# A change to a kernel

A Trainium2 kernel in Tile. Each change is traced through the code before it is run; then its result is given, and at the end why.

## The inputs

From the reference program:

~~~python
kernel_name = 'mk_seq_preln_d1_jaxref_r8_dd3721'
_drawn_inputs = setup_inputs
def setup_inputs(seed: int=0):
    np.random.seed(seed)
    _w = jnp.asarray
    def _L0_attn_setup():
        import jax, jax.numpy as jnp
        import numpy as np
        B, L, D_IN, D_OUT, H, WIN = (1, 256, 128, 128, 16, 64)
        D_H = D_OUT // H
        key = jax.random.key(seed)
        ks = jax.random.split(key, 5)
        s = 0.02
        return {'x': jax.random.normal(ks[0], (B, L, D_IN), dtype=jnp.float32), 'Wq': jax.random.normal(ks[1], (D_IN, D_OUT), dtype=jnp.float32) * s, 'Wk': jax.random.normal(ks[2], (D_IN, D_OUT), dtype=jnp.float32) * s, 'Wv': jax.random.normal(ks[3], (D_IN, D_OUT), dtype=jnp.float32) * s, 'Wo': jax.random.normal(ks[4], (D_OUT, D_IN), dtype=jnp.float32) * s}
    _L0_attn_in = _L0_attn_setup()
    def _L0_ffn_setup():
        import jax, jax.numpy as jnp
        import numpy as np
        TOP_K = 2
        CAPACITY_FACTOR = 1.0
        key = jax.random.key(seed)
        ks = jax.random.split(key, 4)
        sl, bs, hs, ffn, E = (256, 8, 128, 512, 8)
        x = jax.random.normal(ks[0], (sl, bs, hs), dtype=jnp.float32)
        w_router = jax.random.normal(ks[1], (hs, E), dtype=jnp.float32) * 0.02
        w1 = jax.random.normal(ks[2], (E, hs, ffn), dtype=jnp.float32) * 0.02
        w2 = jax.random.normal(ks[3], (E, ffn, hs), dtype=jnp.float32) * 0.02
        bias = jnp.zeros((1, 1, hs), dtype=jnp.float32)
        return {'x': x, 'w_router': w_router, 'w1': w1, 'w2': w2, 'bias': bias}
    _L0_ffn_in = _L0_ffn_setup()
    _d = {'L0_attn_x': _L0_attn_in['x'], 'L0_attn_Wq': _L0_attn_in['Wq'], 'L0_attn_Wk': _L0_attn_in['Wk'], 'L0_attn_Wv': _L0_attn_in['Wv'], 'L0_attn_Wo': _L0_attn_in['Wo'], 'L0_ffn_w_router': _L0_ffn_in['w_router'], 'L0_ffn_w1': _L0_ffn_in['w1'], 'L0_ffn_w2': _L0_ffn_in['w2'], 'L0_ffn_bias': _L0_ffn_in['bias']}
    _x0 = _d['L0_attn_x']
    _d['L0_attn_x'] = jax.random.normal(jax.random.fold_in(jax.random.key(seed), 1), (8, 1024, 128), dtype=_x0.dtype)
    del _x0
    return _d
def setup_inputs(seed=0):
    import zlib
    import numpy as np
    out = dict(_drawn_inputs(seed))
    spreads = {'L0_ffn_bias': (0.0, 0.1)}
    factors = {'L0_attn_Wq': 8.0,
     'L0_attn_Wk': 8.0,
     'L0_attn_Wv': 8.0,
     'L0_attn_Wo': 7.971,
     'L0_ffn_w_router': 5.303,
     'L0_ffn_w1': 4.756,
     'L0_ffn_w2': 4.689}
    for name, (base, spread) in spreads.items():
        noise = np.random.default_rng([zlib.crc32(name.encode()), seed]).standard_normal(out[name].shape)
        drawn = base * np.exp(spread * noise) if base else spread * noise
        out[name] = jnp.asarray(drawn.astype(out[name].dtype))
    for name, factor in factors.items():
        out[name] = (out[name] * factor).astype(out[name].dtype)
    return out
~~~

## The kernel

This version passes the check below. Parts that the changes do not touch are left out, as marked.

~~~python
from contextlib import ExitStack
import concourse.bass as bass
import concourse.tile as tile
from concourse import mybir
from concourse.masks import make_identity
from concourse._compat import with_exitstack
F32 = mybir.dt.float32
BF16 = mybir.dt.bfloat16
I32 = mybir.dt.int32
AF = mybir.ActivationFunctionType
ALU = mybir.AluOpType
AX = mybir.AxisListType
PSUM = bass.MemoryType.PSUM
DRAM = bass.MemoryType.DRAM
P = 128
D = 128
H = 16
DH = D // H
WIN = 64
E = 8
TOP_K = 2
FFN = 512
W = D + 4
EPS = 1e-5
NEG = -1.0e30
NQ = 4
PE_, DVE_, ACT_, POOL_ = (
    mybir.EngineType.PE, mybir.EngineType.DVE, mybir.EngineType.Activation,
    mybir.EngineType.Pool,
)
def bc(ap, n):
    return ap.unsqueeze(2).to_broadcast([ap.shape[0], ap.shape[1], n])
def bc_mid(ap, n):
    return ap.unsqueeze(1).to_broadcast([ap.shape[0], n, ap.shape[1]])
def run(steps, n=None):
    while n is None or n > 0:
        if next(steps, steps) is steps:
            break
        n = None if n is None else n - 1
# ... lines 40 to 53 left out
):
    nc = tc.nc
    B, L, _ = x.shape
    NJ = L // P
    NT = B * NJ
    T = B * L
    CAP = TOP_K * T // E
    NSLOT = E * CAP
    NS = CAP // P
    NW = 2 * NJ
    LP = L + WIN
    HALF = L // 2
    KB = WIN + 32
    SCALE = DH ** -0.5
    const = ctx.enter_context(tc.tile_pool(name="const", bufs=1))
    big = ctx.enter_context(tc.tile_pool(name="big", bufs=1))
    wpool = ctx.enter_context(tc.tile_pool(name="wpool", bufs=2))
    dram = ctx.enter_context(tc.tile_pool(name="dram", bufs=1, space=DRAM))
    xb = dram.tile([NSLOT, W], F32, tag="xb", name="xb")
    acc = dram.tile([T + CAP, D], F32, tag="acc", name="acc")
    def apart(put, group):
        tc.declare_no_dep(put.ins, group=group, reason="no two of them write one row")
        tc.add_to_no_dep_group(group, put.ins)
    def load_w(e):
        w1_sb = wpool.tile([P, FFN], F32, tag="w1", name=f"w1_{e}")
        w2_sb = wpool.tile([P, FFN // P, D], F32, tag="w2", name=f"w2_{e}")
        nc.sync.dma_start(out=w1_sb, in_=w1[e])
        nc.sync.dma_start(out=w2_sb, in_=w2[e].rearrange("(c p) d -> p c d", p=P))
        return w1_sb, w2_sb
    ident = const.tile([P, P], F32, tag="ident", name="ident")
    with ExitStack() as ph:
        c1 = ph.enter_context(tc.tile_pool(name="c1", bufs=1))
        xr = ph.enter_context(tc.tile_pool(name="xr", bufs=5))
        a1 = ph.enter_context(tc.tile_pool(name="a1", bufs=1))
        a2 = ph.enter_context(tc.tile_pool(name="a2", bufs=2))
        a3 = ph.enter_context(tc.tile_pool(name="a3", bufs=3))
        ps_u = ph.enter_context(tc.tile_pool(name="ps_u", bufs=3, space=PSUM))
        ps_t = ph.enter_context(tc.tile_pool(name="ps_t", bufs=2, space=PSUM))
        ph.enter_context(tc.manual_schedule(engines={PE_, DVE_, ACT_, POOL_}))
        xrow = {}
        def load_x(b):
            if b < B:
                xrow[b] = xr.tile([P, NJ, D], F32, tag="x", name=f"x_{b}")
                x_b = x[b].rearrange("(j p) d -> p j d", p=P)
                for half in (slice(0, 4), slice(4, 8)) if b == 0 else (slice(0, 8),):
                    nc.sync.dma_start(out=xrow[b][:, half], in_=x_b[:, half])
        load_x(0)
        wq_in = c1.tile([P, D], F32, tag="wqi", name="wq_in")
        wk_in = c1.tile([P, D], F32, tag="wki", name="wk_in")
        wv_sb = c1.tile([P, D], F32, tag="wv", name="wv_sb")
        wo_sb = c1.tile([P, D], F32, tag="wo", name="wo_sb")
        wr_sb = c1.tile([P, E], F32, tag="wr", name="wr_sb")
        bias_sb = c1.tile([P, D], F32, tag="bias", name="bias_sb")
# ... lines 107 to 114 left out
        m32 = c1.tile([32, 4 * P + 2 * KB], F32, tag="m32", name="m32")
# ... lines 116 to 119 left out
        nc.gpsimd.memset(m32, 0.0)
        def select(t, cmp, base, pattern, mult):
            nc.gpsimd.affine_select(
                out=t, in_=t, compare_op=cmp, fill=NEG, base=base,
                pattern=pattern, channel_multiplier=mult,
            )
# ... lines 126 to 132 left out
        i32s = c1.tile([P, 32], F32, tag="i32s", name="i32s")
# ... lines 134 to 136 left out
        i32 = c1.tile([P, 8, 32], BF16, tag="i32", name="i32")
        nc.vector.tensor_copy(i32, bc_mid(i32s, 8))
        i32f = c1.tile([32, 4, 32], F32, tag="i32f", name="i32f")
        nc.vector.tensor_copy(i32f, bc_mid(i32s[0:32], 4))
        selr = c1.tile([P, 4], F32, tag="selr", name="selr")
        nc.vector.tensor_tensor(selr, i32s[:, 0:4], i32s[:, 4:8], ALU.add)
        nc.vector.tensor_tensor(selr, selr, i32s[:, 8:12], ALU.add)
        sel = c1.tile([P, 4, P], BF16, tag="sel", name="sel")
        nc.vector.tensor_scalar(sel, bc(selr, P), -1.0, None, ALU.mult)
        ident_b = c1.tile([P, P], BF16, tag="identb", name="ident_b")
        nc.vector.tensor_copy(ident_b, ident)
        padq = c1.tile([P, 4, 32], BF16, tag="padq", name="padq")
        nc.vector.tensor_copy(padq, bc(i32s[:, 0:4], 32))
        ms = c1.tile([P, 4, KB], BF16, tag="ms", name="ms")
        mt = c1.tile([P, 2, 2, P], BF16, tag="mt", name="mt")
        padk = c1.tile([P, 4, KB], BF16, tag="padk", name="padk")
        def masks():
            pmk = ps_u.tile([P, 2, 512], F32, tag="u", name="pmk")
# ... lines 155 to 165 left out
        wq_sb = c1.tile([P, D], F32, tag="wq", name="wq_sb")
        wk_sb = c1.tile([P, D], F32, tag="wk", name="wk_sb")
        for t_sb, t_in in ((wq_sb, wq_in), (wk_sb, wk_in)):
            nc.scalar.copy(
                t_sb.rearrange("p (g d r) -> p g d r", g=NQ, r=4),
                t_in.rearrange("p (g r d) -> p g d r", g=NQ, r=4),
            )
        lt = c1.tile([P, P], F32, tag="lt", name="lt")
        ones = c1.tile([P, P], F32, tag="ones", name="ones")
        rev = c1.tile([P, E], F32, tag="rev", name="rev")
        first_slot = c1.tile([P, E], F32, tag="fs", name="first_slot")
        tok = c1.tile([P, NT], F32, tag="tok", name="tok")
        zeros = c1.tile([P, NS, W], F32, tag="zeros", name="zeros")
        cnt = [
            c1.tile([P, NJ + 1, E], F32, tag=f"cnt{i}", name=f"cnt{i}") for i in range(2)
        ]
        last_cnt = None
        def late_constants():
            nc.gpsimd.memset(lt, 1.0)
            nc.gpsimd.affine_select(
                out=lt, in_=lt, compare_op=ALU.is_gt, fill=0.0, base=0,
                pattern=[[1, P]], channel_multiplier=-1,
            )
            nc.gpsimd.memset(ones, 1.0)
            for e in range(E):
                nc.gpsimd.memset(rev[:, e : e + 1], float(E - e))
                nc.gpsimd.memset(first_slot[:, e : e + 1], float(e * CAP))
            tok_i = c1.tile([P, NT], I32, tag="toki", name="tok_i")
            nc.gpsimd.iota(tok_i, pattern=[[P, NT]], base=0, channel_multiplier=1)
            nc.gpsimd.tensor_copy(tok, tok_i)
            nc.gpsimd.memset(zeros, 0.0)
            slot_i = c1.tile([P, NS], I32, tag="sloti", name="slot_i")
            nc.gpsimd.iota(slot_i, pattern=[[1, NS]], base=T, channel_multiplier=NS)
            nc.gpsimd.tensor_copy(zeros[:, :, W - 1], slot_i)
            nc.gpsimd.memset(cnt[1][:, NJ, :], 0.0)
        def clear_xb(e):
            nc.scalar.dma_start(
                out=xb[e * CAP : (e + 1) * CAP, :].rearrange("(p n) d -> p n d", p=P), in_=zeros
            )
        kt_b, kbd_b, qbd_b, xnt_b, mx_b = [], [], [], [], []
        for i in range(2):
            xnt_b.append(a1.tile([P, LP], F32, tag=f"xnt{i}", name=f"xnt{i}"))
            kt_b.append(a1.tile([P, LP], F32, tag=f"kt{i}", name=f"kt{i}"))
            kbd_b.append(a1.tile([P, 4, HALF + WIN], F32, tag=f"kbd{i}", name=f"kbd{i}"))
            qbd_b.append(a1.tile([P, 4, HALF], F32, tag=f"qbd{i}", name=f"qbd{i}"))
            mx_b.append(a1.tile([P, 4, 32], BF16, tag=f"mx{i}", name=f"mx{i}"))
            nc.gpsimd.memset(xnt_b[i][:, 0:WIN], 0.0)
            nc.gpsimd.memset(kt_b[i][:, 0:WIN], 0.0)
        vbd_b = [
            a1.tile([P, 4, NQ, 4, 32], F32, tag=f"vbd{k}", name=f"vbd{k}") for k in range(4)
        ]
        obd = a1.tile([P, 4, 32], F32, tag="obd", name="obd")
        nc.gpsimd.memset(obd, 0.0)
        for r in range(4):
            nc.gpsimd.memset(obd[:, r, DH * r : DH * (r + 1)], 1.0)
        def constant_parts(i):
            nc.gpsimd.memset(kbd_b[i], 0.0)
            nc.gpsimd.memset(qbd_b[i], 0.0)
            nc.gpsimd.memset(mx_b[i], 0.0)
            nc.gpsimd.memset(vbd_b[2 * i], 0.0)
            nc.gpsimd.memset(vbd_b[2 * i + 1], 0.0)
        def inv_sqrt(v, name, on):
            y = a2.tile(list(v.shape), F32, tag=f"ln_y{v.shape[1]}", name=f"y_{name}")
            t = a2.tile(list(v.shape), F32, tag=f"ln_t{v.shape[1]}", name=f"t_{name}")
            yi = y.bitcast(I32)
            nc.vector.tensor_scalar(yi, v.bitcast(I32), 1, None, ALU.logical_shift_right)
            nc.vector.tensor_scalar(yi, yi, -1, 0x5F3759DF, ALU.mult, ALU.add)
            on.tensor_scalar(v, v, -0.5, None, ALU.mult)
            for i in range(3):
                on.tensor_tensor(t, y, y, ALU.mult)
                on.tensor_tensor(t, t, v, ALU.mult)
                if on is nc.vector:
                    on.scalar_tensor_tensor(
                        v if i == 2 else y, t, 1.5, y, op0=ALU.add, op1=ALU.mult
                    )
                else:
                    on.tensor_scalar(t, t, 1.5, None, ALU.add)
                    on.tensor_tensor(v if i == 2 else y, t, y, ALU.mult)
        def layernorm(src, dst, name, own="", rows_on=nc.gpsimd):
            n = src.shape[1]
            s = a2.tile([P, n], F32, tag="ln_s" + own, name=f"s_{name}")
            nc.vector.tensor_reduce(out=s, in_=src, axis=AX.X, op=ALU.add)
            nc.vector.tensor_scalar(s, s, 1.0 / D, None, ALU.mult)
            rows_on.tensor_tensor(dst, src, bc(s, D), ALU.subtract)
            yield
            sq = a1.tile([P, D], F32, tag="ln_sq", name=f"sq_{name}")
            r = a2.tile([P, n], F32, tag="ln_r" + own, name=f"r_{name}")
            for j in range(n):
                nc.scalar.activation(sq, dst[:, j], AF.Square, accum_out=r[:, j : j + 1])
            yield
            nc.vector.tensor_scalar(r, r, 1.0 / D, EPS, ALU.mult, ALU.add)
            inv_sqrt(r, name, rows_on)
            rows_on.tensor_tensor(dst, dst, bc(r, D), ALU.mult)
        def transpose_tiles(src, dst, name):
            n = src.shape[1]
            pt = ps_t.tile([P, 4, P], F32, tag="pt", name=f"tp_{name}")
            for k in range(n):
                nc.tensor.transpose(pt[:, k, :], src[:, k, :], ident)
            nc.vector.tensor_copy(dst, pt[:, 0:n].rearrange("p k t -> p (k t)"))
        xns, qts, units, ctxs = {}, {}, {}, {}
        def normalise(b):
            xn = xns[b] = a2.tile([P, NJ, D], F32, tag="xn", name=f"xn_{b}")
            yield from layernorm(xrow[b], xn, f"a{b}")
            yield
        def normalise_half(b, i):
            if i == 0:
                xns[b] = a2.tile([P, NJ, D], F32, tag="xn", name=f"xn_{b}")
            half = slice(4 * i, 4 * i + 4)
            yield from layernorm(
                xrow[b][:, half], xns[b][:, half], f"a{b}_{i}", f"_{4 * i}", nc.vector
            )
            yield
        def turn(b, i):
            transpose_tiles(
                xns[b][:, 4 * i : 4 * i + 4],
                xnt_b[b % 2][:, WIN + i * HALF : WIN + (i + 1) * HALF], f"x{b}_{i}",
            )
        def queries_keys(b, i):
            if i == 0:
                qts[b] = a2.tile([P, L], F32, tag="qt", name=f"qt_{b}")
            xnt, qt, kt = xnt_b[b % 2], qts[b], kt_b[b % 2]
            cols = slice(i * HALF, (i + 1) * HALF)
            pcols = slice(WIN + i * HALF, WIN + (i + 1) * HALF)
            pq = ps_t.tile([P, 512], F32, tag="pt", name=f"pq_{b}_{i}")
            nc.tensor.matmul(pq, lhsT=wq_sb, rhs=xnt[:, pcols], start=True, stop=True)
            nc.vector.tensor_scalar(qt[:, cols], pq, SCALE, None, ALU.mult)
            pk = ps_t.tile([P, 512], F32, tag="pt", name=f"pk_{b}_{i}")
            nc.tensor.matmul(pk, lhsT=wk_sb, rhs=xnt[:, pcols], start=True, stop=True)
            nc.vector.tensor_copy(kt[:, pcols], pk)
        def diagonal(vbd):
            return bass.AP(
                tensor=vbd.tensor, offset=vbd.offset,
                ap=[list(vbd.ap[0]), list(vbd.ap[1]), [32 + DH, 4], [1, DH]],
            )
        def values(b, i):
            xnt = xnt_b[b % 2]
            pv = ps_t.tile([P, 4, D], F32, tag="pt", name=f"pv_{b}_{i}")
            for k in range(4):
                w0 = (4 * i + k) * 64
                nc.tensor.matmul(
                    pv[:, k, :], lhsT=xnt[:, w0 : w0 + P], rhs=wv_sb, start=True, stop=True
                )
            vbd = vbd_b[i].rearrange("p k g r c -> p (k g) (r c)")
            nc.scalar.copy(
                diagonal(vbd), pv.rearrange("p k (g r d) -> p (k g) r d", g=NQ, r=4)
            )
        def steps_of(*calls):
            for call, *args in calls:
                call(*args)
                yield
        def prepare(b):
            return steps_of(
                (turn, b, 0), (turn, b, 1), (queries_keys, b, 0), (queries_keys, b, 1),
                *((values, b, i) for i in range(4)),
            )
        def spread(b, i):
            qt, kt, qbd, kbd = qts[b], kt_b[b % 2], qbd_b[i], kbd_b[i]
            for r in range(4):
                nc.sync.dma_start(
                    out=qbd[r::4, r, :], in_=qt[r::4, i * HALF : (i + 1) * HALF]
                )
                nc.sync.dma_start(
                    out=kbd[r::4, r, :], in_=kt[r::4, i * HALF : (i + 1) * HALF + WIN]
                )
        def quad(g):
            return slice(32 * g, 32 * (g + 1))
        def scores(b, j):
            c0 = (j % 4) * P
            qt, kbd, mxs = qts[b], kbd_b[j // 4], mx_b[j % 2]
            mx = a2.tile([P, NQ, 4], F32, tag="mx", name=f"mx_{b}_{j}")
            for u in range(2):
                units[u] = ps_u.tile([P, 2, 512], F32, tag="u", name=f"s_{b}_{j}_{u}")
            def place(g, qs):
                return units[g // 2][qs, g % 2, 0 : 4 * KB].rearrange("p (r k) -> p r k", r=4)
            for g in range(NQ):
                nc.tensor.matmul(
                    place(g, slice(0, P)),
                    lhsT=i32[quad(g), 0:4, :].rearrange("p n q -> p (n q)"), rhs=ms[quad(g)],
                    start=True, stop=False, skip_group_check=True, tile_position=(32 * g, 0),
                )
            if j == 0:
                for g in range(NQ):
                    nc.tensor.matmul(
                        place(g, slice(0, P)),
                        lhsT=padq[quad(g)].rearrange("p n q -> p (n q)"), rhs=padk[quad(g)],
                        start=False, stop=False, skip_group_check=True,
                        tile_position=(32 * g, 0),
                    )
            for blk in range(4):
                for g in range(NQ):
                    q0 = j * P + 32 * blk
                    nc.tensor.matmul(
                        place(g, slice(32 * blk, 32 * (blk + 1))),
                        lhsT=qt[quad(g), q0 : q0 + 32],
                        rhs=kbd[quad(g), :, c0 + 32 * blk : c0 + 32 * blk + KB],
                        start=False, stop=True, skip_group_check=True,
                        tile_position=(32 * g, 32 * blk),
                    )
            for u in range(2):
                nc.vector.tensor_reduce(
                    out=mx[:, 2 * u : 2 * u + 2, :],
                    in_=units[u][:, :, 0 : 4 * KB].rearrange("p g (r k) -> p g r k", r=4),
                    axis=AX.X, op=ALU.max,
                )
            hi, mid, lo = (mxs[:, :, 4 * k : 4 * k + 4] for k in range(3))
            rest = a2.tile([P, NQ, 4], F32, tag="mxr", name=f"mxr_{b}_{j}")
            nc.vector.tensor_copy(hi, mx)
            nc.vector.tensor_tensor(rest, mx, hi, ALU.subtract)
            nc.vector.tensor_copy(mid, rest)
            nc.vector.tensor_tensor(lo, rest, mid, ALU.subtract)
        def turn_max(b, j):
            pm = ps_t.tile([P, P], BF16, tag="pt", name=f"pm_{b}_{j}")
            nc.tensor.transpose(pm, mx_b[j % 2].rearrange("p g c -> p (g c)"), ident_b)
            mxt = a2.tile([P, 2, 64], BF16, tag="mxt", name=f"mxt_{b}_{j}")
            nc.scalar.copy(mxt.rearrange("p w q -> p (w q)"), pm)
            return mxt
        def probs(b, j, mxt):
            kt, qbd = kt_b[b % 2], qbd_b[j // 4]
            pr = a2.tile([P, NQ, 2, 4, 64], F32, tag="pr", name=f"pr_{b}_{j}")
            for u in range(2):
                units[u] = ps_u.tile([P, 2, 2, 4, 64], F32, tag="u", name=f"t_{b}_{j}_{u}")
            for hq in range(2):
                for g in range(NQ):
                    to = units[g // 2][:, g % 2, :, :, 32 * hq : 32 * (hq + 1)]
                    if j:
                        nc.tensor.matmul(
                            to, lhsT=mt[quad(g), 0, hq, :],
                            rhs=i32[quad(g)].rearrange("p (w r) q -> p w r q", w=2),
                            start=hq == 0, stop=False, skip_group_check=True,
                            tile_position=(32 * g, 0),
                        )
                        continue
                    for w in range(2):
                        nc.tensor.matmul(
                            to[:, w], lhsT=mt[quad(g), 1 - w, hq, :], rhs=i32[quad(g), 0:4],
                            start=hq == 0 and w == 0, stop=False, skip_group_check=True,
                            tile_position=(32 * g, 0),
                        )
            for w in range(2):
                q0 = j * P + 64 * w
                c0 = q0 % HALF
                for g in range(NQ):
                    nc.tensor.matmul(
                        units[g // 2][:, g % 2, w], lhsT=kt[quad(g), q0 : q0 + P],
                        rhs=qbd[quad(g), :, c0 : c0 + 64],
                        start=False, stop=False, skip_group_check=True,
                        tile_position=(32 * g, 0),
                    )
            for r in range(4):
                for g in range(NQ):
                    nc.tensor.matmul(
                        units[g // 2][:, g % 2, :, r, :], lhsT=sel[quad(g), r, :],
                        rhs=mxt[quad(g)], start=False, stop=True, skip_group_check=True,
                        tile_position=(32 * g, 0),
                    )
            for u in range(2):
                nc.scalar.activation(pr[:, 2 * u : 2 * u + 2], units[u], AF.Exp)
            return pr
        def attend(b, j, pr, ctT):
            vbd = vbd_b[j // 2]
            av = ps_t.tile([P, 2, P], F32, tag="pt", name=f"av_{b}_{j}")
            for w in range(2):
                for i in range(2):
                    for r in range(4):
                        for g in range(NQ):
                            nc.tensor.matmul(
                                av[quad(g), i, 64 * w : 64 * (w + 1)],
                                lhsT=obd[:, r, :] if i else vbd[:, 2 * (j % 2) + w, g, r, :],
                                rhs=pr[:, g, w, r, :], start=r == 0, stop=r == 3,
                                skip_group_check=True, tile_position=(0, 32 * g),
                            )
            rd = a3.tile([P, P], F32, tag="rd", name=f"rd_{b}_{j}")
            nc.vector.reciprocal(rd, av[:, 1])
            nc.vector.tensor_tensor(ctT[:, j * P : (j + 1) * P], av[:, 0], rd, ALU.mult)
        pieces = [0]
        def finish(b, j0, j1, last=False):
            nonlocal last_cnt
            n, name = j1 - j0, f"{b}_{j0}"
            fours = [(i, min(4, n - i)) for i in range(0, n, 4)]
            ctT, rows = ctxs[b][:, j0 * P : j1 * P], xrow[b][:, j0:j1]
            tiles = slice(b * NJ + j0, b * NJ + j1)
            own = "" if n == NJ else f"_{j0}"
            def tall(tag):
                return a1.tile([P, n * P], F32, tag=tag + own, name=f"{tag}_{name}")
            def small(tag, *shape, dtype=F32):
                pool = a1 if own else a2
                return pool.tile([P, n, *shape], dtype, tag=tag + own, name=f"{tag}_{name}")
            for i, m in fours:
                po = ps_t.tile([P, 4, D], F32, tag="pt", name=f"po_{name}_{i}")
                for k in range(m):
                    nc.tensor.matmul(
                        po[:, k, :], lhsT=ctT[:, (i + k) * P : (i + k + 1) * P],
                        rhs=wo_sb, start=True, stop=True,
                    )
                nc.vector.tensor_tensor(rows[:, i : i + m], po[:, 0:m], rows[:, i : i + m], ALU.add)
                yield
            xe2 = small("xn2", W)
            xn2 = xe2[:, :, 0:D]
            yield from layernorm(rows, xn2, f"f{name}", own, nc.vector if last else nc.gpsimd)
            nc.gpsimd.tensor_copy(xe2[:, :, D + 3], tok[:, tiles])
            yield
            xT2 = tall("xT2")
            for i, m in fours:
                transpose_tiles(xn2[:, i : i + m], xT2[:, i * P : (i + m) * P], f"r{name}_{i}")
                yield
            def keep():
                t0 = b * L + j0 * P
                nc.sync.dma_start(
                    out=acc[t0 : t0 + n * P, :].rearrange("(j p) d -> p j d", p=P), in_=rows
                )
            if not last:
                nc.gpsimd.tensor_tensor(rows, rows, bc_mid(bias_sb, n), ALU.add)
                keep()
            plg = ps_t.tile([P, NJ, E], F32, tag="pt", name=f"plg_{name}")[:, 0:n]
            for j in range(n):
                nc.tensor.matmul(
                    plg[:, j, :], lhsT=xT2[:, j * P : (j + 1) * P], rhs=wr_sb,
                    start=True, stop=True,
                )
            lmx = small("lmx")
            nc.vector.tensor_reduce(out=lmx, in_=plg, axis=AX.X, op=ALU.max)
            pe = small("pe", E)
            nc.vector.tensor_tensor(pe, plg, bc(lmx, E), ALU.subtract)
            nc.scalar.activation(pe, pe, AF.Exp)
            yield
            lsum = small("lsum")
            nc.vector.tensor_reduce(out=lsum, in_=pe, axis=AX.X, op=ALU.add)
            nc.vector.reciprocal(lsum, lsum)
            nc.vector.tensor_tensor(pe, pe, bc(lsum, E), ALU.mult)
            hot = []
            for k in range(TOP_K):
                top = xe2[:, :, D + k]
                nc.vector.tensor_reduce(out=top, in_=pe, axis=AX.X, op=ALU.max)
                rk = small(f"rk{k}", E)
                nc.vector.tensor_tensor(rk, pe, bc(top, E), ALU.is_equal)
# ... lines 501 to 517 left out
            pc = ps_t.tile([P, 2, NJ * E], F32, tag="pt", name=f"pc_{name}")
# ... lines 519 to 579 left out
        rest = normalise_half(0, 1)
        run(rest, 1)
        behind = [
            (rest, iter((2,))),
            (
                steps_of(
                    (turn, 0, 1), (queries_keys, 0, 1), (spread, 0, 1),
                    *((values, 0, i) for i in (1, 2, 3)),
                ),
                iter((0, 3, 1, 1, 1)),
            ),
            (normalise(1), iter((0, 0, 1, 1, 1))),
        ]
        todo = None
        for i, (b, j) in enumerate(tiles):
            end = b == B - 1
            if j == 0:
                ctxs[b] = a2.tile([P, L], F32, tag="ctx", name=f"ctx_{b}")
                load_x(b + 3)
                spread(b, 1) if b else None
                if not end:
                    pace = (0, 1, 1, 2, 1, 1, 0, 1, 0, 1) if b else (0, 0, 0, 0, 2, 2, 1, 1, 1, 1)
                    behind.append((prepare(b + 1), iter(pace)))
                if b + 2 < B:
                    behind.append((normalise(b + 2), iter((0, 0, 0, 0, 0, 1, 1, 2))))
                if b:
                    pace = (1, 1, 1, 1, 1, 0, 2, 1, 1, 1, 1, 1, 1, 1) + (2,) * 4
                    if b >= B - 2:
                        pace = (1, 2, 1, 1, 0, 2, 1, 2, 1, 2, 2, 3, 3, 3)
                    behind.append((finish(b - 1, 0, NJ), iter(pace)))
            if j == (5 if b else 6) and not end:
                spread(b + 1, 0)
            if b == 0 and j:
                clear_xb(j - 1)
            if b == 0 and j == NJ - 1:
                clear_xb(j)
                nc.scalar.dma_start(
                    out=acc[T:, :].rearrange("(p n) d -> p n d", p=P), in_=zeros[:, :, 0:D]
                )
            if i + 1 < len(tiles):
                scores(*tiles[i + 1])
            if todo is not None:
                attend(*todo)
            if end and j == 4:
                behind.append((finish(b, 0, 4, True), iter((1, 2, 1, 1))))
            if end and j == 6:
                behind.append((finish(b, 4, 6, True), iter((1, 1))))
            todo = (b, j, probs(b, j, mxt), ctxs[b])
            if i + 1 < len(tiles):
                mxt = turn_max(*tiles[i + 1])
            for steps, pace in behind:
                run(steps, next(pace, 0))
        attend(*todo)
        behind = [steps for steps, pace in behind] + [finish(B - 1, 6, NJ, True)]
        while behind:
            behind = [steps for steps in behind if next(steps, steps) is not steps]
    NG = CAP // 512
    NC = FFN // P
    with ExitStack() as ph:
        f2 = ph.enter_context(tc.tile_pool(name="f2", bufs=2))
        f3 = ph.enter_context(tc.tile_pool(name="f3", bufs=3))
        f4 = ph.enter_context(tc.tile_pool(name="f4", bufs=8))
        ps_tr = ph.enter_context(tc.tile_pool(name="ps_tr", bufs=2, space=PSUM))
        ps_h = ph.enter_context(tc.tile_pool(name="ps_h", bufs=4, space=PSUM))
        ps_y = ph.enter_context(tc.tile_pool(name="ps_y", bufs=2, space=PSUM))
        ws, xes, gates, dests = {}, {}, {}, {}
        def load_e(e):
            ws[e] = load_w(e)
            xe = f2.tile([P, NS, W], F32, tag="xe", name=f"xe_{e}")
            nc.sync.dma_start(
                out=xe, in_=xb[e * CAP : (e + 1) * CAP, :].rearrange("(p n) d -> p n d", p=P)
            )
            xes[e] = xe
        def route_e(e):
            g0, g1, r0, tk = (xes[e][:, :, D + i] for i in range(4))
            gt = f4.tile([P, NS], F32, tag="gt", name=f"gt_{e}")
            first = f2.tile([P, NS], F32, tag="first", name=f"first_{e}")
            dest = f4.tile([P, NS], I32, tag="dest", name=f"dest_{e}")
            nc.vector.tensor_scalar(first, r0, float(E - e), None, ALU.is_equal)
            nc.vector.tensor_tensor(gt, g0, g1, ALU.subtract)
            nc.vector.tensor_tensor(gt, gt, first, ALU.mult)
            nc.vector.tensor_tensor(gt, gt, g1, ALU.add)
            nc.vector.tensor_copy(dest, tk)
            gates[e], dests[e] = gt, dest
        def stage_t(e, g):
            pt = ps_tr.tile([P, 4, P], F32, tag="tr", name=f"xt_{e}_{g}")
            for k in range(4):
                nc.tensor.transpose(pt[:, k, :], xes[e][:, 4 * g + k, 0:D], ident)
            xt = f3.tile([P, 512], F32, tag="xt", name=f"xts_{e}_{g}")
            nc.vector.tensor_copy(xt, pt.rearrange("p k t -> p (k t)"))
            return xt
        def stage_h(e, g, xt):
            hT = f3.tile([P, NC, 512], F32, tag="hT", name=f"hT_{e}_{g}")
            for c in range(NC):
                hp = ps_h.tile([P, 512], F32, tag="h", name=f"hp_{e}_{g}_{c}")
                nc.tensor.matmul(
                    hp, lhsT=ws[e][0][:, c * P : (c + 1) * P], rhs=xt, start=True, stop=True
                )
                nc.scalar.activation(hT[:, c, :], hp, AF.Gelu_apprx_tanh)
            return hT
        def stage_y(e, g, hT):
            yp = ps_y.tile([P, 4, D], F32, tag="y", name=f"yp_{e}_{g}")
# ... lines 682 to 687 left out
            ye = f4.tile([P, 4, D], F32, tag="ye", name=f"ye_{e}_{g}")
            nc.vector.tensor_tensor(ye, yp, bc(gates[e][:, 4 * g : 4 * g + 4], D), ALU.mult)
            for k in range(4):
                n = 4 * g + k
                put = nc.gpsimd.indirect_dma_start(
                    out=acc[:, :],
                    out_offset=bass.IndirectOffsetOnAxis(ap=dests[e][:, n : n + 1], axis=0),
                    in_=ye[:, k, :],
                    in_offset=None,
                    bounds_check=T + CAP - 1,
                    oob_is_err=True,
                    compute_op=ALU.add,
                )
                apart(put, f"acc{e}")
        items = [(e, g) for e in range(E) for g in range(NG)]
        load_e(0)
# ... lines 704 to 724 left out
_INS = [
# ... lines 726 to 728 left out
_OUTS = [((8, 1024, 128), "float32")]
def kernel(**inputs):
# ... lines 731 to 737 left out
    for name in _INS:
        a = _np.ascontiguousarray(inputs[name])
        arrays[f"in_{name}_dram"] = a
        args.append(nc.dram_tensor(f"in_{name}_dram", a.shape, _mybir.dt.from_np(a.dtype), kind="ExternalInput").ap())
    for i, (shape, dtype) in enumerate(_OUTS):
        dt = _mybir.dt.from_np(_np.dtype(dtype))
        args.append(nc.dram_tensor(f"out_{i}_dram", shape, dt, kind="ExternalOutput").ap())
# ... lines 745 to 750 left out
~~~

## The check

Each version is built for the chip and then run in the instruction-level simulator with its race detector on. The run must end, and the outputs must be finite and agree with the reference within bounds. A version can fail by a data race, a semaphore race, a deadlock, NaN or inf, wrong values, a read of memory that it has not written, or a refusal by the build. The simulator fills memory that was never written with NaN and refuses most reads of bytes that still belong to an earlier tile. Tile gives a tile its slot at its first write; tiles of one tag take their slots in the order in which the code first writes them, while other ready work may be reordered; a deadlock over slots is found when the kernel is built.

## Change 1, to the kernel above

~~~diff
--- before.py
+++ after.py
@@ -70,9 +70,9 @@
     wpool = ctx.enter_context(tc.tile_pool(name="wpool", bufs=2))
     dram = ctx.enter_context(tc.tile_pool(name="dram", bufs=1, space=DRAM))
     xb = dram.tile([NSLOT, W], F32, tag="xb", name="xb")
-    acc = dram.tile([T + CAP, D], F32, tag="acc", name="acc")
+    acc = dram.tile([T + P, D], F32, tag="acc", name="acc")
     def apart(put, group):
-        tc.declare_no_dep(put.ins, group=group, reason="no two of them write one row")
+        tc.declare_no_dep(put.ins, group=group, reason="no two of them write a token's row")
         tc.add_to_no_dep_group(group, put.ins)
     def load_w(e):
         w1_sb = wpool.tile([P, FFN], F32, tag="w1", name=f"w1_{e}")
@@ -175,7 +175,7 @@
         rev = c1.tile([P, E], F32, tag="rev", name="rev")
         first_slot = c1.tile([P, E], F32, tag="fs", name="first_slot")
         tok = c1.tile([P, NT], F32, tag="tok", name="tok")
-        zeros = c1.tile([P, NS, W], F32, tag="zeros", name="zeros")
+        zeros = c1.tile([P, W], F32, tag="zeros", name="zeros")
         cnt = [
             c1.tile([P, NJ + 1, E], F32, tag=f"cnt{i}", name=f"cnt{i}") for i in range(2)
         ]
@@ -194,13 +194,14 @@
             nc.gpsimd.iota(tok_i, pattern=[[P, NT]], base=0, channel_multiplier=1)
             nc.gpsimd.tensor_copy(tok, tok_i)
             nc.gpsimd.memset(zeros, 0.0)
-            slot_i = c1.tile([P, NS], I32, tag="sloti", name="slot_i")
-            nc.gpsimd.iota(slot_i, pattern=[[1, NS]], base=T, channel_multiplier=NS)
-            nc.gpsimd.tensor_copy(zeros[:, :, W - 1], slot_i)
+            slot_i = c1.tile([P, 1], I32, tag="sloti", name="slot_i")
+            nc.gpsimd.iota(slot_i, pattern=[[0, 1]], base=T, channel_multiplier=1)
+            nc.gpsimd.tensor_copy(zeros[:, W - 1 :], slot_i)
             nc.gpsimd.memset(cnt[1][:, NJ, :], 0.0)
         def clear_xb(e):
             nc.scalar.dma_start(
-                out=xb[e * CAP : (e + 1) * CAP, :].rearrange("(p n) d -> p n d", p=P), in_=zeros
+                out=xb[e * CAP : (e + 1) * CAP, :].rearrange("(p n) d -> p n d", p=P),
+                in_=bc_mid(zeros, NS),
             )
         kt_b, kbd_b, qbd_b, xnt_b, mx_b = [], [], [], [], []
         for i in range(2):
@@ -208,7 +209,7 @@
             kt_b.append(a1.tile([P, LP], F32, tag=f"kt{i}", name=f"kt{i}"))
             kbd_b.append(a1.tile([P, 4, HALF + WIN], F32, tag=f"kbd{i}", name=f"kbd{i}"))
             qbd_b.append(a1.tile([P, 4, HALF], F32, tag=f"qbd{i}", name=f"qbd{i}"))
-            mx_b.append(a1.tile([P, 4, 32], BF16, tag=f"mx{i}", name=f"mx{i}"))
+            mx_b.append(a1.tile([P, NQ, 32], F32, tag=f"mx{i}", name=f"mx{i}"))
             nc.gpsimd.memset(xnt_b[i][:, 0:WIN], 0.0)
             nc.gpsimd.memset(kt_b[i][:, 0:WIN], 0.0)
         vbd_b = [
@@ -241,44 +242,58 @@
                 else:
                     on.tensor_scalar(t, t, 1.5, None, ALU.add)
                     on.tensor_tensor(v if i == 2 else y, t, y, ALU.mult)
-        def layernorm(src, dst, name, own="", rows_on=nc.gpsimd):
+        def center(src, dst, name, on):
             n = src.shape[1]
-            s = a2.tile([P, n], F32, tag="ln_s" + own, name=f"s_{name}")
+            s = a2.tile([P, n], F32, tag=f"ln_s{n}", name=f"s_{name}")
             nc.vector.tensor_reduce(out=s, in_=src, axis=AX.X, op=ALU.add)
             nc.vector.tensor_scalar(s, s, 1.0 / D, None, ALU.mult)
-            rows_on.tensor_tensor(dst, src, bc(s, D), ALU.subtract)
+            on.tensor_tensor(dst, src, bc(s, D), ALU.subtract)
+        def squares(rows, r, name):
+            sq = a1.tile([P, D], F32, tag="ln_sq", name=f"sq_{name}")
+            for j in range(rows.shape[1]):
+                nc.scalar.activation(sq, rows[:, j], AF.Square, accum_out=r[:, j : j + 1])
+        def scale(r, name, on, *parts):
+            nc.vector.tensor_scalar(r, r, 1.0 / D, EPS, ALU.mult, ALU.add)
+            inv_sqrt(r, name, on)
+            for rows, cols in parts:
+                on.tensor_tensor(rows, rows, bc(r[:, cols], D), ALU.mult)
+        def layernorm(src, dst, name, on):
+            n = src.shape[1]
+            center(src, dst, name, on)
             yield
-            sq = a1.tile([P, D], F32, tag="ln_sq", name=f"sq_{name}")
-            r = a2.tile([P, n], F32, tag="ln_r" + own, name=f"r_{name}")
-            for j in range(n):
-                nc.scalar.activation(sq, dst[:, j], AF.Square, accum_out=r[:, j : j + 1])
+            r = a2.tile([P, n], F32, tag=f"ln_r{n}", name=f"r_{name}")
+            squares(dst, r, name)
             yield
-            nc.vector.tensor_scalar(r, r, 1.0 / D, EPS, ALU.mult, ALU.add)
-            inv_sqrt(r, name, rows_on)
-            rows_on.tensor_tensor(dst, dst, bc(r, D), ALU.mult)
-        def transpose_tiles(src, dst, name):
+            scale(r, name, on, (dst, slice(0, n)))
+        def transpose_tiles(src, dst, name, copy=nc.vector.tensor_copy):
             n = src.shape[1]
             pt = ps_t.tile([P, 4, P], F32, tag="pt", name=f"tp_{name}")
             for k in range(n):
                 nc.tensor.transpose(pt[:, k, :], src[:, k, :], ident)
-            nc.vector.tensor_copy(dst, pt[:, 0:n].rearrange("p k t -> p (k t)"))
+            copy(dst, pt[:, 0:n].rearrange("p k t -> p (k t)"))
         xns, qts, units, ctxs = {}, {}, {}, {}
+        pairs = {}
         def normalise(b):
             xn = xns[b] = a2.tile([P, NJ, D], F32, tag="xn", name=f"xn_{b}")
-            yield from layernorm(xrow[b], xn, f"a{b}")
+            if b < 3:
+                yield from layernorm(xrow[b], xn, f"a{b}", nc.gpsimd)
+            else:
+                center(xrow[b], xn, f"a{b}", nc.gpsimd)
+                yield
+                pairs[b - 3] = a2.tile([P, 2 * NJ], F32, tag="ln_rr", name=f"rr_{b}")
+                squares(xn, pairs[b - 3][:, NJ:], f"a{b}")
             yield
         def normalise_half(b, i):
             if i == 0:
                 xns[b] = a2.tile([P, NJ, D], F32, tag="xn", name=f"xn_{b}")
             half = slice(4 * i, 4 * i + 4)
-            yield from layernorm(
-                xrow[b][:, half], xns[b][:, half], f"a{b}_{i}", f"_{4 * i}", nc.vector
-            )
+            yield from layernorm(xrow[b][:, half], xns[b][:, half], f"a{b}_{i}", nc.vector)
             yield
         def turn(b, i):
             transpose_tiles(
                 xns[b][:, 4 * i : 4 * i + 4],
                 xnt_b[b % 2][:, WIN + i * HALF : WIN + (i + 1) * HALF], f"x{b}_{i}",
+                nc.scalar.copy if b else nc.vector.tensor_copy,
             )
         def queries_keys(b, i):
             if i == 0:
@@ -288,7 +303,7 @@
             pcols = slice(WIN + i * HALF, WIN + (i + 1) * HALF)
             pq = ps_t.tile([P, 512], F32, tag="pt", name=f"pq_{b}_{i}")
             nc.tensor.matmul(pq, lhsT=wq_sb, rhs=xnt[:, pcols], start=True, stop=True)
-            nc.vector.tensor_scalar(qt[:, cols], pq, SCALE, None, ALU.mult)
+            nc.scalar.mul(qt[:, cols], pq, SCALE)
             pk = ps_t.tile([P, 512], F32, tag="pt", name=f"pk_{b}_{i}")
             nc.tensor.matmul(pk, lhsT=wk_sb, rhs=xnt[:, pcols], start=True, stop=True)
             nc.vector.tensor_copy(kt[:, pcols], pk)
@@ -329,10 +344,11 @@
                 )
         def quad(g):
             return slice(32 * g, 32 * (g + 1))
+        def upper(mx):
+            return mx.rearrange("p g c -> p (g c)").bitcast(BF16)[:, 1::2]
         def scores(b, j):
             c0 = (j % 4) * P
-            qt, kbd, mxs = qts[b], kbd_b[j // 4], mx_b[j % 2]
-            mx = a2.tile([P, NQ, 4], F32, tag="mx", name=f"mx_{b}_{j}")
+            qt, kbd, mx = qts[b], kbd_b[j // 4], mx_b[j % 2]
             for u in range(2):
                 units[u] = ps_u.tile([P, 2, 512], F32, tag="u", name=f"s_{b}_{j}_{u}")
             def place(g, qs):
@@ -363,19 +379,19 @@
                     )
             for u in range(2):
                 nc.vector.tensor_reduce(
-                    out=mx[:, 2 * u : 2 * u + 2, :],
+                    out=mx[:, 2 * u : 2 * u + 2, 0:4],
                     in_=units[u][:, :, 0 : 4 * KB].rearrange("p g (r k) -> p g r k", r=4),
                     axis=AX.X, op=ALU.max,
                 )
-            hi, mid, lo = (mxs[:, :, 4 * k : 4 * k + 4] for k in range(3))
-            rest = a2.tile([P, NQ, 4], F32, tag="mxr", name=f"mxr_{b}_{j}")
-            nc.vector.tensor_copy(hi, mx)
-            nc.vector.tensor_tensor(rest, mx, hi, ALU.subtract)
-            nc.vector.tensor_copy(mid, rest)
-            nc.vector.tensor_tensor(lo, rest, mid, ALU.subtract)
+            top = upper(mx).rearrange("p (g c) -> p g c", g=NQ)
+            for k in range(2):
+                part = slice(4 * k, 4 * k + 4)
+                nc.vector.tensor_tensor(
+                    mx[:, :, 4 * k + 4 : 4 * k + 8], mx[:, :, part], top[:, :, part], ALU.subtract
+                )
         def turn_max(b, j):
             pm = ps_t.tile([P, P], BF16, tag="pt", name=f"pm_{b}_{j}")
-            nc.tensor.transpose(pm, mx_b[j % 2].rearrange("p g c -> p (g c)"), ident_b)
+            nc.tensor.transpose(pm, upper(mx_b[j % 2]), ident_b)
             mxt = a2.tile([P, 2, 64], BF16, tag="mxt", name=f"mxt_{b}_{j}")
             nc.scalar.copy(mxt.rearrange("p w q -> p (w q)"), pm)
             return mxt
@@ -425,31 +441,42 @@
             vbd = vbd_b[j // 2]
             av = ps_t.tile([P, 2, P], F32, tag="pt", name=f"av_{b}_{j}")
             for w in range(2):
-                for i in range(2):
-                    for r in range(4):
-                        for g in range(NQ):
-                            nc.tensor.matmul(
-                                av[quad(g), i, 64 * w : 64 * (w + 1)],
-                                lhsT=obd[:, r, :] if i else vbd[:, 2 * (j % 2) + w, g, r, :],
-                                rhs=pr[:, g, w, r, :], start=r == 0, stop=r == 3,
-                                skip_group_check=True, tile_position=(0, 32 * g),
-                            )
+                for r in range(4):
+                    for g in range(NQ):
+                        nc.tensor.matmul(
+                            av[quad(g), 0, 64 * w : 64 * (w + 1)],
+                            lhsT=vbd[:, 2 * (j % 2) + w, g, r, :], rhs=pr[:, g, w, r, :],
+                            start=r == 0, stop=r == 3,
+                            skip_group_check=True, tile_position=(0, 32 * g),
+                        )
+            for r in range(4):
+                for g in range(NQ):
+                    nc.tensor.matmul(
+                        av[quad(g), 1, :], lhsT=obd[:, r, :], rhs=pr[:, g, :, r, :],
+                        start=r == 0, stop=r == 3,
+                        skip_group_check=True, tile_position=(0, 32 * g),
+                    )
             rd = a3.tile([P, P], F32, tag="rd", name=f"rd_{b}_{j}")
             nc.vector.reciprocal(rd, av[:, 1])
             nc.vector.tensor_tensor(ctT[:, j * P : (j + 1) * P], av[:, 0], rd, ALU.mult)
-        pieces = [0]
+        pieces, whole = [0], {}
         def finish(b, j0, j1, last=False):
             nonlocal last_cnt
             n, name = j1 - j0, f"{b}_{j0}"
             fours = [(i, min(4, n - i)) for i in range(0, n, 4)]
             ctT, rows = ctxs[b][:, j0 * P : j1 * P], xrow[b][:, j0:j1]
             tiles = slice(b * NJ + j0, b * NJ + j1)
-            own = "" if n == NJ else f"_{j0}"
-            def tall(tag):
-                return a1.tile([P, n * P], F32, tag=tag + own, name=f"{tag}_{name}")
             def small(tag, *shape, dtype=F32):
-                pool = a1 if own else a2
-                return pool.tile([P, n, *shape], dtype, tag=tag + own, name=f"{tag}_{name}")
+                if last:
+                    return a1.tile(
+                        [P, n, *shape], dtype, tag=f"{tag}_{j0}", name=f"{tag}_{name}"
+                    )
+                if (tag, b) not in whole:
+                    whole[tag, b] = (a3 if tag == "xn2" else a2).tile(
+                        [P, NJ, *shape], dtype, tag=tag, name=f"{tag}_{name}"
+                    )
+                return whole[tag, b][:, j0:j1]
+            on = nc.vector if last else nc.gpsimd
             for i, m in fours:
                 po = ps_t.tile([P, 4, D], F32, tag="pt", name=f"po_{name}_{i}")
                 for k in range(m):
@@ -461,10 +488,20 @@
                 yield
             xe2 = small("xn2", W)
             xn2 = xe2[:, :, 0:D]
-            yield from layernorm(rows, xn2, f"f{name}", own, nc.vector if last else nc.gpsimd)
+            if n == NJ:
+                center(rows, xn2, f"f{name}", on)
+                yield
+                r = pairs.pop(b)
+                squares(xn2, r[:, 0:NJ], f"f{name}")
+                yield
+                scale(r, f"f{name}", on, (xn2, slice(0, NJ)), (xns[b + 3], slice(NJ, 2 * NJ)))
+            else:
+                yield from layernorm(rows, xn2, f"f{name}", on)
             nc.gpsimd.tensor_copy(xe2[:, :, D + 3], tok[:, tiles])
             yield
-            xT2 = tall("xT2")
+            xT2 = a1.tile(
+                [P, n * P], F32, tag=f"xT2_{j0}" if last else f"xT2_{n}", name=f"xT2_{name}"
+            )
             for i, m in fours:
                 transpose_tiles(xn2[:, i : i + m], xT2[:, i * P : (i + m) * P], f"r{name}_{i}")
                 yield
@@ -473,9 +510,6 @@
                 nc.sync.dma_start(
                     out=acc[t0 : t0 + n * P, :].rearrange("(j p) d -> p j d", p=P), in_=rows
                 )
-            if not last:
-                nc.gpsimd.tensor_tensor(rows, rows, bc_mid(bias_sb, n), ALU.add)
-                keep()
             plg = ps_t.tile([P, NJ, E], F32, tag="pt", name=f"plg_{name}")[:, 0:n]
             for j in range(n):
                 nc.tensor.matmul(
@@ -488,6 +522,9 @@
             nc.vector.tensor_tensor(pe, plg, bc(lmx, E), ALU.subtract)
             nc.scalar.activation(pe, pe, AF.Exp)
             yield
+            if not last:
+                nc.gpsimd.tensor_tensor(rows, rows, bc_mid(bias_sb, n), ALU.add)
+                keep()
             lsum = small("lsum")
             nc.vector.tensor_reduce(out=lsum, in_=pe, axis=AX.X, op=ALU.add)
             nc.vector.reciprocal(lsum, lsum)
@@ -588,7 +625,8 @@
                 ),
                 iter((0, 3, 1, 1, 1)),
             ),
-            (normalise(1), iter((0, 0, 1, 1, 1))),
+            (normalise(1), iter((0, 1, 1, 1))),
+            (normalise(2), iter((0, 0, 0, 0, 1, 1, 1))),
         ]
         todo = None
         for i, (b, j) in enumerate(tiles):
@@ -598,15 +636,10 @@
                 load_x(b + 3)
                 spread(b, 1) if b else None
                 if not end:
-                    pace = (0, 1, 1, 2, 1, 1, 0, 1, 0, 1) if b else (0, 0, 0, 0, 2, 2, 1, 1, 1, 1)
+                    pace = (0, 1, 1, 1, 2, 1, 0, 1, 0, 1) if b else (0, 0, 0, 0, 2, 2, 1, 1, 1, 1)
                     behind.append((prepare(b + 1), iter(pace)))
-                if b + 2 < B:
-                    behind.append((normalise(b + 2), iter((0, 0, 0, 0, 0, 1, 1, 2))))
-                if b:
-                    pace = (1, 1, 1, 1, 1, 0, 2, 1, 1, 1, 1, 1, 1, 1) + (2,) * 4
-                    if b >= B - 2:
-                        pace = (1, 2, 1, 1, 0, 2, 1, 2, 1, 2, 2, 3, 3, 3)
-                    behind.append((finish(b - 1, 0, NJ), iter(pace)))
+            if j == 6 and b + 3 < B:
+                behind.append((normalise(b + 3), iter((1, 1))))
             if j == (5 if b else 6) and not end:
                 spread(b + 1, 0)
             if b == 0 and j:
@@ -614,16 +647,25 @@
             if b == 0 and j == NJ - 1:
                 clear_xb(j)
                 nc.scalar.dma_start(
-                    out=acc[T:, :].rearrange("(p n) d -> p n d", p=P), in_=zeros[:, :, 0:D]
+                    out=acc[T:, :], in_=zeros[:, 0:D]
                 )
             if i + 1 < len(tiles):
                 scores(*tiles[i + 1])
             if todo is not None:
                 attend(*todo)
+            if j == 0 and 1 <= b <= 5:
+                pace = (1, 2, 1, 1, 0, 2, 1, 1)
+                pace += (2, 2, 3, 3, 2) if b == 5 else (1,) * 12
+                behind.append((finish(b - 1, 0, NJ), iter(pace)))
+            if j == 4 and b in (5, 6):
+                behind.append((finish(b, 0, 4), iter((2, 1, 1, 0, 1, 1, 2, 1, 2, 1, 1, 2))))
+            if j == 0 and b in (6, 7):
+                pace = (2, 1, 1, 0, 1, 1, 2, 1, 2, 2, 2) if b == 6 else (2, 1, 1, 1, 1, 2, 1, 4)
+                behind.append((finish(b - 1, 4, NJ), iter(pace)))
             if end and j == 4:
-                behind.append((finish(b, 0, 4, True), iter((1, 2, 1, 1))))
+                behind.append((finish(b, 0, 4, True), iter((2, 2, 1, 1))))
             if end and j == 6:
-                behind.append((finish(b, 4, 6, True), iter((1, 1))))
+                behind.append((finish(b, 4, 6, True), iter((2, 1))))
             todo = (b, j, probs(b, j, mxt), ctxs[b])
             if i + 1 < len(tiles):
                 mxt = turn_max(*tiles[i + 1])
@@ -694,7 +736,7 @@
                     out_offset=bass.IndirectOffsetOnAxis(ap=dests[e][:, n : n + 1], axis=0),
                     in_=ye[:, k, :],
                     in_offset=None,
-                    bounds_check=T + CAP - 1,
+                    bounds_check=T + P - 1,
                     oob_is_err=True,
                     compute_op=ALU.add,
                 )
~~~

### Trace

1. The hunks, in order. Constants: T = 8192, CAP = 2048, NS = 16, NJ = 8, W = 132.
- `acc` goes from T+CAP to T+P rows; the `apart` reason is reworded.
- `zeros` becomes [P, W], `slot_i` [P, 1]; `clear_xb` broadcasts with `bc_mid`.
- `mx_b` becomes F32 [P, 4, 32].
- `layernorm` splits into `center`, `squares`, `scale`; tags `ln_s{n}`, `ln_r{n}`.
- `normalise(b>=3)` defers its scale through `pairs` (tag `ln_rr`, a2).
- The `turn` copy (b > 0) and the q scale move to ScalarE, reading PSUM tag `pt`.
- `scores` and `turn_max` use the bf16 view `upper(mx)`.
- `attend` regroups its matmuls into `av`.
- `finish`: `whole` tiles, `xn2` in a3, `xT2` tags, paired scale, `keep()` one step later.
- New paces; batches 5 and 6 finish in halves.
- Pad rows `acc[T:]` zeroed from `zeros[:, 0:D]`; `bounds_check=T + P - 1`.

2. Destination of an empty slot. Before, `iota(pattern=[[1, NS]], base=T, channel_multiplier=NS)` gave slot (p, n) row T + 16p + n, one row per slot. Now `iota(pattern=[[0, 1]], base=T, channel_multiplier=1)` gives T + p, and `bc_mid(zeros, NS)` copies it to all 16 slots of partition p. `route_e` reads column D+3 = W−1 as `tk` into `dest`. The largest index is 8319 = T+P−1, inside `acc` and the bound. The rows are zeroed at b = 0, j = 7, so the accumulate reads written bytes. A repeating DMA source is allowed by the Trainium skill, "DMA: Bandwidth & Descriptors".

3. Do two scatters of one expert write one row? `stage_y` issues one `indirect_dma_start` per n = 4g + k with `dests[e][:, n : n + 1]` and `compute_op=ALU.add`. Inside one DMA the 128 indices stay distinct. Across n they do not: if slots (p, n) and (p, n') are both empty, both DMAs read, add to and write row T + p. `apart(put, f"acc{e}")` removes the dependencies among the 16 puts of expert e, so no semaphore separates one put from the next. The same skill page states that two DMAs through one engine or queue are not ordered, and that an accumulating DMA needs a wait on the earlier DMA touching its bytes.

4. Do such slots exist? Assignments number 2·8192 = 16384 = NSLOT, so every overflow in one expert leaves empty slots in another. The mean load is exactly 2048, and a random router scaled by 5.303 spreads loads by far more than 16. The slot arithmetic of `finish` is left out. Whichever slots are filled, an expert with more than 128 empty slots has two on one partition. If slots fill upward from `first_slot`, an expert with 1900 tokens leaves partitions 119 to 127 wholly empty, and all 16 puts hit row T+127. The added values are `yp` times a gate of 0 on rows that hold no token, so the sums stay right. The accesses are still unordered writes to the same DRAM bytes. The old layout made the old reason, "no two of them write one row", true; the new wording concedes the pad rows.

5. `pairs`. `normalise(b+3)` joins at j = 6 for b = 0..4: `center` at j = 6, `squares` into columns 8:16 at j = 7, filling `pairs[0..4]`. `finish(b-1, 0, NJ)` runs for b = 1..5 and pops keys 0..4. Its cumulative steps are 1, 3, 4, 5, 5, 7, 8, 9. Step 4 (j = 2) pops and writes columns 0:8; step 5 (j = 3) scales all 16. So `xns[3]` is scaled at b = 1, j = 3 and first read by `turn(3, 0)` at b = 2, j = 1. Last trip: `xns[7]` is scaled at b = 5, j = 3 and read at b = 6.

6. Slots. Tag `xn` has 2. `xns[2]` is written at b = 0, j = 4, after `turn(0, 1)`. `xns[3]` at j = 6 needs the slot of `xns[1]`, whose two turns are traced at j = 4. `xns[4]` at b = 1, j = 6 follows the turns of batch 2 at j = 1, 2. Tag `x` has 5: `load_x(5)` at b = 2, j = 0 needs x_0, whose `keep()` is step 9 at b = 1, j = 7. `load_x(7)` likewise follows `keep()` of batch 2. `normalise(1)` scales at j = 3, ahead of the turns at j = 4. No cycle shows among these.

7. Half finishes. `finish(5, 0, 4)` is appended after `attend(5, 3)`, and `finish(5, 4, 8)` after `attend(5, 7)`, so the `ctx` columns are written. `finish(4)` reaches step 9 at b = 5, j = 7; the matching step 7 of `finish(5, 0, 4)` comes at b = 6, j = 2, when `finish(4)` is at 16. `xn2` of batches 4, 5, 6 can be live together at b = 6, j = 4, which the 3 slots of a3 hold. Tag `xT2_4` has one slot, and each user writes it in one step and reads it in the next. The counting order and the number of remaining steps lie in the left-out part of `finish`.

8. `upper(mx)`. The odd bf16 elements are the high halves of the fp32 words, a truncated bf16. Columns 4:8 get max − hi, and columns 8:12 get the next remainder. Three truncated parts carry 24 bits, and `sel` sums rows 0:4, 4:8, 8:12 as before. Columns 12:32 keep the zeros of `memset(mx_b[i], 0.0)`. The view starts 2 bytes in, a multiple of the bf16 size. The stride is on the transpose input; the output `pm` stays unit-step with 128 elements.

9. `attend`. `av` is 2·128·4 = 1024 bytes, one bank. Per quadrant the groups run w = 0, w = 1, then the sums, each finishing r = 0..3 before the next `start`. The Trainium skill, "PSUM — Partial Sum Buffer", says a first matmul clears bits and not data, so finished results survive. The rhs `pr[:, g, :, r, :]` has 2·64 columns in (w, q) order, matching `av[quad(g), 1, :]`.

10. Engines and space. ScalarE may read PSUM, and Tile orders `pq` and `pt` against their matmuls. GpSimd's `scale` touches SBUF only. `zeros` frees 15·528 = 7920 bytes per partition. The third `xn2` slot costs 4224, `xT2_4` 1024 more, `mx_b` 512 more, the small tags little. The total does not grow.

11. Weighing. The schedule, the max split and the PSUM regrouping close on printed lines, with some risk left in the unseen routing order and slot use. The fault that follows from printed lines is in steps 3 and 4: accumulating scatters declared independent now share pad rows T + p whenever an expert is under capacity, which these inputs make near certain. It arises in the expert phase and does not alter outputs. A pass would need the detector to honour the declaration on overlapping rows. The forecast is a data race on `acc`.

Verdict before the run: it fails with a data race (chance of passing: 30 in 100).

### Result

The version failed with a data race.

~~~text
RaceCondition: Single-core race (core 0)
READ(acc_67) without proper synchronization with prior op WRITE(acc_67) that updates DMASW0_49 to 304, but this READ only waited on DMASW0_49 >= 288. Both are SDMA packets (numbered per (queue, engine) ring, over the whole run, in the order their producers registered them): prior is packet #144 on SWDGE queue 0 (qPoolDynamic) engine 15; current is packet #145 on SWDGE queue 0 (qPoolDynamic) engine 15: same ring (engine 15), but no packet from #144 up to (not including) #145 carries DMB, and a bit on the later packet itself orders nothing before it. Remedy: DMB on the earlier packet (or one bet [cut]
Prior Instruction I-10700 :  PL DMACopy wait:S[DVE_49]>=1024 out=[dt.float32@acc_67_set:[[128, 8320], [1, 128]]] in=[dt.float32@ye_1_0_10696_set:[[512, 128], [1, 128]], dt.int32@dest_1_10435_set:[[16, 128], [1, 1]], R[Pool_val_8319_10698]] queue=qPoolDynamic mode=Copy oob_is_err=True cce_op=AluOpType.add single_packet=False ant_dge_precooked=False  update:S[DMASW0_49]+=16
Current Instruction I-10703 :  PL DMACopy wait:S[DMASW1_49]>=288 out=[dt.float32@acc_67_set:[[128, 8320], [1, 128]]] in=[dt.float32@ye_1_0_10696_set+128:[[512, 128], [1, 128]], dt.int32@dest_1_10435_set+1:[[16, 128], [1, 1]], R[Pool_val_8319_10701]] queue=qPoolDynamic mode=Copy oob_is_err=True cce_op=AluOpType.add single_packet=False ant_dge_precooked=False  update:S[DMASW1_49]+=16
~~~

## Trying a fix

Steps 3 and 4 found it: I-10700 and I-10703, packets #144 and #145, are expert 1's puts for `dest_1` columns 0 and 1, unordered on `acc_67`. Each empty slot needs its own row; adding `n * P` in `route_e` supplies that with `zeros` still small.

~~~diff
--- before.py
+++ after.py
@@ -71,7 +71,7 @@
     dram = ctx.enter_context(tc.tile_pool(name="dram", bufs=1, space=DRAM))
     xb = dram.tile([NSLOT, W], F32, tag="xb", name="xb")
-    acc = dram.tile([T + P, D], F32, tag="acc", name="acc")
+    acc = dram.tile([T + CAP, D], F32, tag="acc", name="acc")
     def apart(put, group):
-        tc.declare_no_dep(put.ins, group=group, reason="no two of them write a token's row")
+        tc.declare_no_dep(put.ins, group=group, reason="no two of them write one row")
         tc.add_to_no_dep_group(group, put.ins)
     def load_w(e):
@@ -82,4 +82,5 @@
         return w1_sb, w2_sb
     ident = const.tile([P, P], F32, tag="ident", name="ident")
+    pads = const.tile([P, NS], F32, tag="pads", name="pads")
     with ExitStack() as ph:
         c1 = ph.enter_context(tc.tile_pool(name="c1", bufs=1))
@@ -198,4 +199,7 @@
             nc.gpsimd.iota(slot_i, pattern=[[0, 1]], base=T, channel_multiplier=1)
             nc.gpsimd.tensor_copy(zeros[:, W - 1 :], slot_i)
+            pads_i = c1.tile([P, NS], I32, tag="padsi", name="pads_i")
+            nc.gpsimd.iota(pads_i, pattern=[[P, NS]], base=0, channel_multiplier=0)
+            nc.gpsimd.tensor_copy(pads, pads_i)
             nc.gpsimd.memset(cnt[1][:, NJ, :], 0.0)
         def clear_xb(e):
@@ -648,5 +652,6 @@
                 clear_xb(j)
                 nc.scalar.dma_start(
-                    out=acc[T:, :], in_=zeros[:, 0:D]
+                    out=acc[T:, :].rearrange("(p n) d -> p n d", p=P),
+                    in_=bc_mid(zeros[:, 0:D], NS),
                 )
             if i + 1 < len(tiles):
@@ -702,5 +707,9 @@
             nc.vector.tensor_tensor(gt, gt, first, ALU.mult)
             nc.vector.tensor_tensor(gt, gt, g1, ALU.add)
-            nc.vector.tensor_copy(dest, tk)
+            nc.vector.scalar_tensor_tensor(
+                first, tk, float(T - 1), pads, op0=ALU.is_gt, op1=ALU.mult
+            )
+            nc.vector.tensor_tensor(first, first, tk, ALU.add)
+            nc.vector.tensor_copy(dest, first)
             gates[e], dests[e] = gt, dest
         def stage_t(e, g):
@@ -737,5 +746,5 @@
                     in_=ye[:, k, :],
                     in_offset=None,
-                    bounds_check=T + P - 1,
+                    bounds_check=T + CAP - 1,
                     oob_is_err=True,
                     compute_op=ALU.add,
~~~

An empty slot (p, n) now goes to row T + p + 128n, so all 2048 destinations differ and the largest, 10239, meets the bound; token rows stay below 8192 and get 0 added. `pads` and `pads_i` cost 64 bytes each per partition, against 7920 that `zeros` freed. All pad rows are still zeroed. The first run stopped in expert 1, so later experts and the outputs remain unseen, a moderate risk. Chance of passing: 88 in 100.

The patched version passed the check.

The pass confirms that separate rows for empty slots end the race and that the later experts and the outputs hold; it was not run on a chip. For the check this cures the fault: the 16 puts of an expert stay free of dependencies among themselves. It gives up the smaller `acc` and its shorter zeroing, while `zeros` stays [P, W]. Between one put and another, separate rows are needed only among the empty slots of one expert, and only while its puts are declared independent; leaving out `apart` would instead order the puts, which was not run. No hunk was tested alone.

## Why change 1 failed

The rule that decides the case comes from the Trainium skill, "DMA: Bandwidth & Descriptors": even on one engine and queue, a later DMA's read is not ordered after an earlier DMA's write, so an accumulating DMA must wait for an earlier one on its bytes.

`apart` also stands in the passing kernel. There the rows T + 16p + n kept the puts disjoint, so its declaration was true.

By the code, empty slots have gate 0, so a chip would only lose additions of zero on zeroed pad rows (not run).

On a chip. Only the checker objects to this; by the code and the pages no harm to the result on a chip follows (not run).

The trace in hindsight. Step 3 decided it and holds. Step 4 rested in part on left-out slot arithmetic and on a guess about router spread; the result shows an overlap within expert 1, and the pass of a patch that moves only the empty slots' destinations places it on a pad row. The result settles the doubt of step 11: the declaration does not hide overlapping rows from the detector. Step 7 left the counting order of `finish` open, and step 8 relied on `constant_parts` being called in left-out lines. The patched version keeps that schedule, `upper(mx)` and the regrouped `attend`, and its pass clears them in the simulator only. The trace named no second fault, and none showed.

To carry over. When a change shrinks or broadcasts the dummy destination rows of accumulating scatters declared free of dependencies, compute the destination of an unused slot for every DMA of the group and check that no two DMAs share a row, even where the added value is zero.
